# A change to a kernel

A Trainium2 kernel in raw Bass. Each change is traced through the code before it is run; then its result is given, and at the end why.

## The inputs

From the reference program:

~~~python
kernel_name = 'mk_dlrm_tower_d1_rec_r8_b8f143'
~~~

The reference program's inputs, by name, type and shape:

~~~text
dense_ctx: float32 [2048, 16]
ids: int32 [2048, 39]
tbl_0: float32 [1000, 32]
tbl_1: float32 [125000, 32]
tbl_2: float32 [12500, 32]
tbl_3: float32 [12500, 32]
tbl_4: float32 [1000, 32]
tbl_5: float32 [1250, 32]
tbl_6: float32 [1000, 32]
tbl_7: float32 [1000, 32]
tbl_8: float32 [12500, 32]
tbl_9: float32 [1000, 32]
tbl_10: float32 [1000, 32]
tbl_11: float32 [1000, 32]
tbl_12: float32 [1250, 32]
tbl_13: float32 [125000, 32]
tbl_14: float32 [1000, 32]
tbl_15: float32 [1000, 32]
tbl_16: float32 [125000, 32]
tbl_17: float32 [1250, 32]
tbl_18: float32 [125000, 32]
tbl_19: float32 [1250, 32]
tbl_20: float32 [1250, 32]
tbl_21: float32 [125000, 32]
tbl_22: float32 [125000, 32]
tbl_23: float32 [12500, 32]
tbl_24: float32 [1000, 32]
tbl_25: float32 [12500, 32]
tbl_26: float32 [1000, 32]
tbl_27: float32 [125000, 32]
tbl_28: float32 [1250, 32]
tbl_29: float32 [1000, 32]
tbl_30: float32 [1000, 32]
tbl_31: float32 [1000, 32]
tbl_32: float32 [1250, 32]
tbl_33: float32 [1000, 32]
tbl_34: float32 [1250, 32]
tbl_35: float32 [1250, 32]
tbl_36: float32 [1250, 32]
tbl_37: float32 [1000, 32]
tbl_38: float32 [12500, 32]
W_top1: float32 [757, 512]
b_top1: float32 [512]
W_top2: float32 [512, 256]
b_top2: float32 [256]
W_top3: float32 [256, 1]
L0_rec_w: float32 [32, 741, 32]
~~~

## The kernel

This version passes the check below.

~~~python
import numpy as np
import concourse.bass as bass
from concourse import mybir
from contextlib import ExitStack
P = 128
F = 39
D = 32
B = 2048
NB = 512
NT = B // NB
TPG = NB // P
C = P // D
NG = -(-F // C)
DENSE = 16
H1, H2 = 512, 256
PAIRS = F * (F - 1) // 2
HG, HOT = 7, 3
HP, HK = 125, 8
def fields_in(g):
    return min(C, F - C * g)
HOT_TABLES = {1: ((0, 8), (1, 10), (2, 8), (3, 8)), 2: ((1, 8), (2, 8), (3, 8)), 7: ((0, 10), (1, 8), (2, 8), (3, 8)),
              8: ((0, 10), (1, 8), (2, 10), (3, 10))}
HOT_CHUNKS = sorted(HOT_TABLES)
HOT_SLICES = {g: tuple(n for q, n in HOT_TABLES[g]) for g in HOT_CHUNKS}
def hot(c):
    return c[1] in HOT_TABLES
def gathered(c):
    taken = [q for q, n in HOT_TABLES[c[1]]] if hot(c) else []
    return [q for q in range(fields_in(c[1])) if q not in taken]
def slices_of(g):
    return max(HOT_SLICES[g])
def slice_fields(g, k):
    return [x for x, n in enumerate(HOT_SLICES[g]) if n > k]
HOT_COLS = {}
HOT_ROWS = {}
HOT_FIELD_COLS = 0
HOT_TABLE_ROWS = 0
for g in HOT_CHUNKS:
    HOT_COLS[g] = HOT_FIELD_COLS
    HOT_FIELD_COLS += TPG * len(HOT_SLICES[g])
    for x, n in enumerate(HOT_SLICES[g]):
        HOT_ROWS[g, x] = HOT_TABLE_ROWS
        HOT_TABLE_ROWS += n
PHASES = (0, 1, 2, 3, 7, 8, 4, 5, 6, 9)
def units_of_phase(n):
    g = PHASES[n]
    earlier = PHASES[:n]
    against = [(y, g, C * y + q) for y in earlier if y > g for q in range(fields_in(y))]
    own = [(g, gi, C * g + q) for q in range(fields_in(g)) for gi in sorted(x for x in earlier if x < g) + [g] if C * gi < C * g + q]
    return against + own
UNITS = [u for n in range(NG) for u in units_of_phase(n)]
NU = len(UNITS)
assert sorted(UNITS) == sorted((j // C, gi, j) for j in range(F) for gi in range(j // C + 1) if C * gi < j)
J_FIRST = [min(u for u in range(NU) if UNITS[u][0] == g) for g in range(NG)]
J_LAST = [max(u for u in range(NU) if UNITS[u][0] == g) for g in range(NG)]
UPS = 2
NS = NU // UPS
UPB = 4
NBAT = NU // UPB
SPB = UPB // UPS
UPT = P // C
NZ = -(-(PAIRS + DENSE) // P)
def place_sums():
    free = [(t, v % 4, C * (v // 4)) for t in range(NZ) for v in range(UPT)
            if not (t == NZ - 1 and v % 4 == 0 and C * (v // 4) < DENSE)]
    places, rest = [], []
    for g, gi, j in UNITS:
        n = min(C, j - C * gi)
        rest = [r for r in rest if not free or r[0][0] == free[0][0]]
        fits = sorted((r for r in rest if r[1] >= n), key=lambda r: r[1]) if n < C else []
        if fits:
            (tile, quad, row), room = fits[0]
            rest.remove(fits[0])
        else:
            (tile, quad, row), room = free.pop(0), C
        places.append((tile, quad, row))
        if room > n:
            rest.append(((tile, quad, row + n), room - n))
    return places
PLACES = place_sums()
SELW = 2 * D - 1
ER = 4
PW = 8
NPW = NU // PW
WR = 4
ES = 4
PACED_FROM, PACE_LEAD = 96, 40
E4_SLOT = {0: 0, 1: 2, 2: 3, 3: 1, 7: 2, 8: 3, 4: 0, 5: 1, 6: 0, 9: 1}
OS = 3
PR = 4
TWO_PLACES = (0, 1, 2, 3, 7)
PREP_UNITS = [(16 * k, min(NU, 16 * k + 16)) for k in range(-(-NU // 16))]
PREPS_FIRST = 2
PREPS = {max(4 * k - 11, 3 * k - 6 if k < 4 else 5): k for k in range(PREPS_FIRST, len(PREP_UNITS))}
PREP_LOADS = {max(3, 4 * k - 15): k for k in range(4, len(PREP_UNITS))}
BEGIN = (1, 0, 2)
FIRST_TILE = ((7, 0, None, (0, 0, 0, 1, 1, 1, 2, 2, 2, 2)), (3, 0, 3, ()), (8, 0, None, (5, 5, 6, 6, 7, 7, 8, 8, 9, 9)),
              (4, 0, 12, ()), (1, 1, None, (13, 13, 14, 14, 15, 16, 16, 17, 18, 18)), (5, 0, 20, ()),
              (2, 1, 21, (21, 22, 22, 23, 24, 25, 26, 26)), (6, 0, 28, ()),
              (7, 1, None, (29, 30, 31, 31, 32, 33, 33, 34, 35, 35)), (9, 0, 36, ()), (0, 1, 42, ()), (3, 1, 48, ()))
OTHER_TILES = ((8, 0, None, (1, 2, 3, 4, 5, 6, 7, 7, 8, 8)), (4, 0, 10, ()),
               (1, 1, None, (11, 12, 13, 14, 15, 16, 17, 18, 19, 19)), (5, 0, 20, ()),
               (2, 1, 21, (21, 22, 23, 24, 25, 26, 27, 27)), (6, 0, 28, ()),
               (7, 1, None, (29, 30, 31, 32, 33, 34, 35, 35, 36, 36)), (9, 0, 37, ()), (0, 1, 42, ()), (3, 1, 48, ()))
LAST_TABLE_BATCH = 2
MADE = ((0, 1), (0, 0), (0, 2), (0, 3), (0, 7))
MADE_FIRST = 2
MADE_IN = {0: (((0, 2), 0),), 1: (((0, 2), 1),), 4: (((0, 3), 0), ((0, 3), 1)), 5: (((0, 7), 0),), 6: (((0, 7), 1),)}
MLP_WEIGHTS_BATCH = 44
TABLE_SPLIT = ((0, 112), (112, HP))
def chunks_of_tile(t):
    return [x for x in (OTHER_TILES if t else FIRST_TILE) if t + x[1] < NT]
ORDER = [(0, g) for g in BEGIN] + [(t + nxt, g) for t in range(NT) for g, nxt, turn, slices in chunks_of_tile(t)]
POS = {c: n for n, c in enumerate(ORDER)}
GATHERED = [c for c in ORDER if gathered(c)]
GPOS = {c: n for n, c in enumerate(GATHERED)}
LOOKED = [c for c in ORDER if hot(c)]
LPOS = {c: n for n, c in enumerate(LOOKED)}
LOOK_BEFORE = {c: sum(slices_of(x[1]) for x in LOOKED[:n]) for n, c in enumerate(LOOKED)}
assert len(ORDER) == NT * NG == len(POS)
PAUSES = PACED_FROM - 1 - sum(TPG * len(gathered(c)) for c in GATHERED[:2])
def rows_count(c):
    n = GPOS[c]
    return sum(16 * TPG * len(gathered(GATHERED[x])) for x in range(n % ER, n + 1, ER))
def stores_to(n):
    return len([m for m in range(n + 1) if (m - n) % 2 == 0 and ORDER[m] not in MADE])
def halves_before(c, half):
    n = MADE.index(c)
    return [(MADE[n - 1], half)] if 0 < n < MADE_FIRST else [] if n <= MADE_FIRST and half == 0 else [(MADE[n - (half == 0)], 1 - half)]
def e4_before(c):
    t, g = c
    same = [x for x in PHASES if E4_SLOT[x] == E4_SLOT[g]]
    n = same.index(g)
    return (t, same[n - 1]) if n else (t - 1, same[-1]) if t else None
def e4_loads(c):
    same = [x for x in PHASES if E4_SLOT[x] == E4_SLOT[c[1]]]
    return len(same) * c[0] + same.index(c[1]) + 1
TURNS, TAKES, COMPLETE, INDICES, STACKS = {}, {}, {}, {}, {}
LAST_SLICE = {}
for t in range(NT):
    for g, nxt, turn, slices in chunks_of_tile(t):
        c = (t + nxt, g)
        if turn is not None:
            TURNS.setdefault(NBAT * t + turn, []).append(c)
        for k, b in enumerate(slices):
            TAKES.setdefault(NBAT * t + b, []).append((c, k))
        COMPLETE.setdefault(NBAT * t + max(slices or (turn,)), []).append(c)
        if slices:
            LAST_SLICE[c] = NBAT * t + max(slices)
for c in LOOKED[3:]:
    INDICES.setdefault(LAST_SLICE.get(LOOKED[LPOS[c] - 2], -1) + 1, []).append(c)
for b, cs in COMPLETE.items():
    for c in cs:
        if c in MADE:
            continue
        x = e4_before(c)
        free = NBAT * x[0] + J_LAST[x[1]] // UPB + 1 if x else 0
        STACKS.setdefault(max(b + 2, free), []).append(c)
MLP = ([(1, m, k) for m in range(H1 // P) for k in range(NZ)]
       + [(2, m, k) for m in range(H2 // P) for k in range(H1 // P)]
       + [(3, 0, k) for k in range(H2 // P)])
LAYER_INPUTS = {1: NZ, 2: H1 // P, 3: H2 // P}
ITEM = {(1, m): m for m in range(H1 // P)} | {(2, m): H1 // P + m for m in range(H2 // P)} | {(3, 0): H1 // P + H2 // P}
NI = len(ITEM)
def spread_mlp(last):
    work = {}
    for b in range(3, 39 if last else 48):
        slices = sum(list(x[3]).count(b) for x in OTHER_TILES if not (last and x[1]))
        work[b] = 3 * slices + (3 if any(x[2] == b for x in OTHER_TILES) else 0)
    taken = []
    for n in range(len(MLP)):
        b = min(work, key=lambda b: (work[b], b))
        work[b] += 4
        taken.append(b)
    return sorted(taken)
MLP_AT = {last: spread_mlp(last) for last in (False, True)}
def mlp_pieces(batch, last):
    return [piece for piece, b in zip(MLP, MLP_AT[last]) if b == batch]
def ends_tile(tile):
    return max(u for u in range(NU) if PLACES[u][0] == tile)
OPENS = {u for u in range(NU) if PLACES[u][:2] not in [p[:2] for p in PLACES[:u]]}
CLOSES = {u for u in range(NU) if PLACES[u][:2] not in [p[:2] for p in PLACES[u + 1:]]}
OPENS_TILE = {u for u in OPENS if PLACES[u][0] not in [p[0] for p in PLACES[:u]]}
EARLY = {b: [(m, k) for m in range(2) for k in range(NZ - 1) if b == 40 + 5 * m + k] for b in range(40, NBAT)}
def tower(nc, tables, ids, hot_ids, hot_rows, dense, w, w1, b1, w2, b2, w3, sel_in, ident_in, y):
    F32, F32R, I32 = mybir.dt.float32, mybir.dt.float32r, mybir.dt.int32
    F16, BF16 = mybir.dt.float16, mybir.dt.bfloat16
    ALU, ACT = mybir.AluOpType, mybir.ActivationFunctionType
    with ExitStack() as ctx:
        def sb(name, shape, dt=F32):
            return ctx.enter_context(nc.sbuf_tensor(name, shape, dt))
        def sem(name):
            return ctx.enter_context(nc.semaphore(name))
        w4 = sb("w4", [P, WR, PW * P], F32R)
        eT = sb("eT", [P, NG + len(TWO_PLACES), NB])
        e_rows = sb("e_rows", [P, ER, TPG, P])
        parts = sb("parts", [P, 2, 2, NB], F32R)
        e4 = sb("e4", [P, ES, C, NB], F32R)
        prod = sb("prod", [P, PR, UPS, NB])
        zT = sb("zT", [P, 2, NZ, NB])
        h1 = sb("h1", [P, H1 // P, NB])
        w1s = sb("w1s", [P, NZ, H1])
        w2s = sb("w2s", [P, H1 // P, H2])
        w3s = sb("w3s", [P, H2 // P])
        b1s = sb("b1s", [P, H1 // P])
        b2s = sb("b2s", [P, H2 // P])
        tb = sb("tb", [P, 3, HOT_TABLE_ROWS * D], BF16)
        hot_idx = sb("hot_idx", [P, 2, C * NB], F16)
        one_hot = sb("one_hot", [P, OS, C * NB], BF16)
        idx = sb("idx", [P, NT, F * TPG], I32)
        ids16 = sb("ids16", [P, 2, P], F16)
        sel = sb("sel", [P, SELW])
        rep = sb("rep", [P, P + 2], F32R)
        ident = sb("ident", [P, P])
        dense_g = sb("dense_g", [P, NT, TPG, DENSE])
        row8 = sb("row8", [P, HK])
        row10 = sb("row10", [P, 10])
        h2 = zT[:, :, NZ - H2 // P:NZ, :]
        y_sb = h1[0:1, 0, :]
        pause = w1s[:, 0, :]
        zroom = zT[:, 1, :, :].rearrange("p k n -> p (k n)")
        hroom = h1[:, :, :].rearrange("p m n -> p (m n)")
        w_in_room = [hroom[:, k * NB:(k + 1) * NB] for k in range(2)]
        w_hi_room = [hroom[:, (2 + k) * NB:(3 + k) * NB].bitcast(F32R) for k in range(2)]
        ids_f = prod[:, 0, :, :].rearrange("p u n -> p (u n)")[:, 0:NT * HOT_FIELD_COLS]
        def table_room(g):
            first, rows = HOT_ROWS[g, 0], sum(HOT_SLICES[g])
            if g == HOT_CHUNKS[-1]:
                first = 0
            return zroom[0:HP, first * D:(first + rows) * D]
        def table_part(g, part):
            first, rows = HOT_ROWS[g, 0], sum(HOT_SLICES[g])
            return tb[0:HP, part, first * D:(first + rows) * D]
        scratch = nc.dram_tensor("scratch", (NT, NG, C, D, 2, NB), F32, kind="Internal").ap()
        w_rows = nc.dram_tensor("w_rows", (D, 2, 2, NU * P), F32, kind="Internal").ap()
        hot16 = nc.dram_tensor("hot16", (NT * HOT_FIELD_COLS, P), F16, kind="Internal").ap()
        u_ps = ctx.enter_context(nc.psum_tensor("u_ps", [P, 2, UPS, NB], F32))
        z_ps = ctx.enter_context(nc.psum_tensor("z_ps", [P, 2, NB], F32))
        t_ps = ctx.enter_context(nc.psum_tensor("t_ps", [P, NB], F32))
        m_ps = ctx.enter_context(nc.psum_tensor("m_ps", [P, NB], F32))
        end_ps = [m_ps[:, :], t_ps[:, :], u_ps[:, 0, 0, :], u_ps[:, 0, 1, :],
                  u_ps[:, 1, 0, :], u_ps[:, 1, 1, :], z_ps[:, 0, :]]
        s_idx = sem("s_idx")
        s_ident = sem("s_ident")
        s_row8 = sem("s_row8")
        s_sel = sem("s_sel")
        s_dense = sem("s_dense")
        s_mlpw = sem("s_mlpw")
        s_idf = sem("s_idf")
        s_idt = sem("s_idt")
        s_id16 = sem("s_id16")
        s_hot16 = sem("s_hot16")
        s_row = sem("s_row")
        s_table = [sem(f"s_table{g}") for g in HOT_CHUNKS]
        s_thi = sem("s_thi")
        s_tres = sem("s_tres")
        s_tmid = sem("s_tmid")
        s_tlo = sem("s_tlo")
        s_wraw = [sem(f"s_wraw{r}") for r in range(2)]
        s_whi = sem("s_whi")
        s_wlo = sem("s_wlo")
        s_wout = [sem(f"s_wout{r}") for r in range(2)]
        s_w4 = [sem(f"s_w4{r}") for r in range(WR)]
        s_rows = [sem(f"s_rows{r}") for r in range(ER)]
        s_tp = sem("s_tp")
        s_eh = sem("s_eh")
        s_et = sem("s_et")
        s_el = sem("s_el")
        s_rep = sem("s_rep")
        s_stk = sem("s_stk")
        s_scr = [sem(f"s_scr{r}") for r in range(2)]
        s_e4 = [sem(f"s_e4{r}") for r in range(ES)]
        s_pad = sem("s_pad")
        s_hidx = [sem(f"s_hidx{r}") for r in range(2)]
        s_hot = sem("s_hot")
        s_look = sem("s_look")
        s_u = sem("s_u")
        s_mul = sem("s_mul")
        s_red = sem("s_red")
        s_zc = sem("s_zc")
        s_m = sem("s_m")
        s_mc = sem("s_mc")
        s_y = sem("s_y")
        s_pause = sem("s_pause")
        def e_slot(t, g):
            return NG + TWO_PLACES.index(g) if t % 2 and g in TWO_PLACES else g
        def step_after(t, g):
            return NS * t + J_LAST[g] // UPS + 1
        block = ctx.enter_context(nc.Block())
        @block.gpsimd
        def _(pool):
            pool.wait_ge(s_idx, 16)
            paused = 0
            issued = 0
            for c in GATHERED:
                t, g = c
                r = GPOS[c] % ER
                if GPOS[c] >= ER:
                    pool.wait_ge(s_tp, GPOS[c] - ER + 1)
                for q in gathered(c):
                    f = C * g + q
                    for n in range(TPG):
                        if issued >= PACED_FROM:
                            pool.wait_ge(s_mul, issued - PACE_LEAD + 1)
                        pool.indirect_dma_start(
                            e_rows[:, r, n, D * q:D * q + D], None, tables[f],
                            bass.IndirectOffsetOnAxis(ap=idx[:, t, f * TPG + n:f * TPG + n + 1], axis=0),
                        ).then_inc(s_rows[r], 16)
                        issued += 1
                        if GPOS[c] > 1 and issued < PACED_FROM:
                            if paused:
                                pool.wait_ge(s_pause, paused)
                            nc.gpsimd.memset(pause[:, :], 0.0).then_inc(s_pause, 1)
                            paused += 1
        @block.sync
        def _(sp):
            def bring_piece(t, p):
                n = NPW * t + p
                if n >= NPW * NT:
                    return
                if t == 0:
                    prep = [k for k, (a, b) in enumerate(PREP_UNITS) if a <= PW * p < b][0]
                    sp.wait_ge(s_wout[prep % 2], 64 * (prep // 2 + 1))
                if n >= WR:
                    sp.wait_ge(s_u, (n - WR + 1) * PW // UPS)
                sp.dma_start(w4[:, n % WR, :].bitcast(F32), w_rows.rearrange("a h x n -> (a h x) n")[:, PW * P * p:PW * P * (p + 1)]
                             ).then_inc(s_w4[n % WR], 16)
            def load_table(g):
                room = table_room(g)
                for x, (q, n) in enumerate(HOT_TABLES[g]):
                    at = (HOT_ROWS[g, x] - HOT_ROWS[g, 0]) * D
                    rows = tables[C * g + q].rearrange("(p k) c -> p (k c)", k=n)
                    for a, b in TABLE_SPLIT:
                        sp.dma_start(room[a:b, at:at + n * D], rows[a:b, :]).then_inc(s_table[HOT_CHUNKS.index(g)], 16)
            def load_hot_indices(c):
                t, g = c
                n = LPOS[c]
                if n >= 2:
                    before = LOOKED[n - 2]
                    sp.wait_ge(s_hot, LOOK_BEFORE[before] + slices_of(before[1]))
                cols = len(HOT_SLICES[g]) * TPG
                first = t * HOT_FIELD_COLS + HOT_COLS[g]
                src = hot16[first:first + cols, :].rearrange("(o c) p -> o (c p)", o=1).broadcast_to([P, cols * P])
                sp.dma_start(hot_idx[:, n % 2, 0:cols * P], src).then_inc(s_hidx[n % 2], 16)
            def store_parts(c):
                t, g = c
                n = POS[c]
                rows = D * fields_in(g)
                here = scratch[t, g, 0:fields_in(g)].rearrange("j a h n -> (j a) h n")
                sp.wait_ge(s_eh, n + 1)
                sp.dma_start(here[:, 0, :], parts[0:rows, n % 2, 0, :].bitcast(F32)).then_inc(s_scr[n % 2], 16)
                sp.wait_ge(s_el, n + 1)
                sp.dma_start(here[:, 1, :], parts[0:rows, n % 2, 1, :].bitcast(F32)).then_inc(s_scr[n % 2], 16)
            def stack_chunk(c):
                t, g = c
                nj = fields_in(g)
                x = e4_before(c)
                if x:
                    sp.wait_ge(s_u, step_after(*x))
                sp.wait_ge(s_scr[POS[c] % 2], 32 * stores_to(POS[c]))
                rows = scratch[t, g, 0:nj].rearrange("j a h n -> (a h) j n")
                for x in range(2):
                    sp.dma_start(e4[x:P:2, E4_SLOT[g], 0:nj, :].bitcast(F32), rows).then_inc(s_e4[E4_SLOT[g]], 16)
            sp.dma_start(idx[:, :, :], ids.rearrange("t p n -> p t n")).then_inc(s_idx, 16)
            sp.dma_start(ident[:, :], ident_in).then_inc(s_ident, 16)
            sp.dma_start(row8[:, :], hot_rows).then_inc(s_row8, 16)
            load_table(2)
            sp.wait_ge(s_id16, 1)
            for half in range(2):
                rows = NT * HOT_FIELD_COLS // 2
                sp.dma_start(hot16[half * rows:(half + 1) * rows, :], ids16[0:rows, half, :]).then_inc(s_hot16, 16)
            sp.dma_start(sel[:, :], sel_in).then_inc(s_sel, 16)
            sp.wait_ge(s_hot16, 32)
            load_hot_indices((0, 1))
            load_hot_indices((0, 2))
            load_table(7)
            bring_piece(0, 0)
            bring_piece(0, 1)
            load_hot_indices((0, 7))
            sp.wait_ge(s_tlo, 2)
            load_table(8)
            bring_piece(0, 2)
            sp.dma_start(dense_g[:, :, :, :], dense.rearrange("t p n d -> p t (n d)").rearrange("p t (n d) -> p t n d", d=DENSE)).then_inc(s_dense, 16)
            for t in range(NT):
                for b in range(NBAT):
                    if t == 0 and b == MLP_WEIGHTS_BATCH:
                        sp.wait_ge(s_pause, PAUSES)
                        for dst, src in ((w1s[:, :, :], w1), (w2s[:, :, :], w2), (w3s[:, :], w3), (b1s[:, :], b1), (b2s[:, :], b2)):
                            sp.dma_start(dst, src).then_inc(s_mlpw, 16)
                    for c in COMPLETE.get(NBAT * t + b - 1, ()):
                        if c not in MADE:
                            store_parts(c)
                    for c in STACKS.get(NBAT * t + b, ()):
                        stack_chunk(c)
                    if b * UPB % PW == 0:
                        p = b * UPB // PW + WR - 1
                        bring_piece(t + p // NPW, p % NPW)
                    for c in INDICES.get(NBAT * t + b, ()):
                        load_hot_indices(c)
        @block.tensor
        def _(pe):
            def transpose_ids():
                pe.wait_ge(s_idf, 1)
                pe.wait_ge(s_ident, 16)
                rows = NT * HOT_FIELD_COLS // 2
                for half in range(2):
                    last = nc.tensor.transpose(m_ps[0:rows, half * P:half * P + P], ids_f[:, half * rows:(half + 1) * rows], ident[:, :])
                last.then_inc(s_idt, 1)
            def turn(c):
                pe.wait_ge(s_rows[GPOS[c] % ER], rows_count(c))
                if POS[c] > 0:
                    pe.wait_ge(s_et, POS[c])
                lo, hi = D * gathered(c)[0], D * (gathered(c)[-1] + 1)
                for b in range(TPG):
                    rows = e_rows[:, GPOS[c] % ER, b, lo:hi]
                    if lo == 0:
                        last = nc.tensor.transpose(t_ps[0:hi, b * P:b * P + P], rows, ident[:, :])
                    else:
                        last = nc.tensor.matmul(t_ps[lo:hi, b * P:b * P + P], rows, ident[:, :], start=True, stop=True,
                                                skip_group_check=True)
                last.then_inc(s_tp, 1)
            def look_up(c, k):
                t, g = c
                if k == 0 and POS[c] > 0:
                    pe.wait_ge(s_et, POS[c])
                if k == 0:
                    pe.wait_ge(s_tlo, HOT_CHUNKS.index(g) + 1)
                n = LOOK_BEFORE[c] + k
                pe.wait_ge(s_hot, n + 1)
                sizes = HOT_SLICES[g]
                for part in range(3):
                    for here, x in enumerate(slice_fields(g, k)):
                        col = (HOT_ROWS[g, x] + k) * D
                        q = HOT_TABLES[g][x][0]
                        last = nc.tensor.matmul(t_ps[D * q:D * q + D, :], tb[0:HP, part, col:col + D],
                                                one_hot[0:HP, n % OS, here * NB:(here + 1) * NB],
                                                start=k == 0 and part == 0, stop=k == sizes[x] - 1 and part == 2,
                                                skip_group_check=True)
                last.then_inc(s_look, 1)
            def make_half(c, half):
                n = POS[c]
                pe.wait_ge(s_rep, 1 + C)
                pe.wait_ge(s_el, n + 1)
                for d, k in halves_before(c, half):
                    pe.wait_ge(s_e4[E4_SLOT[d[1]]], 32 * e4_loads(d) - 16 * (1 - k))
                for i in range(UPS):
                    q = UPS * half + i
                    to = u_ps[:, half, i, :] if MADE.index(c) < MADE_FIRST else (m_ps[:, :], z_ps[:, 1, :])[i]
                    own = slice(D * q, D * q + D)
                    for h in range(2):
                        last = nc.tensor.matmul(to, rep[own, 2 - 2 * h:2 - 2 * h + P], parts[own, n % 2, h, :],
                                                start=h == 0, stop=h == 1)
                last.then_inc(s_stk, 1)
            def interact(t, n):
                s = NS * t + n
                if s >= 2:
                    pe.wait_ge(s_mul, s - 1)
                slots = [e_slot(t, UNITS[UPS * n + i][1]) for i in range(UPS)]
                for i in range(UPS):
                    u = UPS * n + i
                    g, gi, j = UNITS[u]
                    if u == J_FIRST[g]:
                        pe.wait_ge(s_e4[E4_SLOT[g]], 32 * e4_loads((t, g)))
                    if u % PW == 0:
                        p = NPW * t + u // PW
                        pe.wait_ge(s_w4[p % WR], 16 * (p // WR + 1))
                    place = i if slots[0] <= slots[1] else 1 - i
                    p = NPW * t + u // PW
                    last = nc.tensor.matmul(u_ps[:, s % 2, place, :], w4[:, p % WR, (u % PW) * P:(u % PW + 1) * P],
                                            e4[:, E4_SLOT[g], j - C * g, :], start=True, stop=True)
                last.then_inc(s_u, 1)
            def add_dense(t):
                bank = (NZ * t + NZ - 1) % 2
                pe.wait_ge(s_dense, 16)
                for b in range(TPG):
                    nc.tensor.matmul(z_ps[0:DENSE, bank, b * P:b * P + P], dense_g[:, t, b, :],
                                     ident[:, :], start=False, stop=False, skip_group_check=True)
            def reduce(t, batch):
                pe.wait_ge(s_mul, NS * t + SPB * (batch + 1))
                if batch == NBAT - 1:
                    add_dense(t)
                for n in range(SPB * batch, SPB * (batch + 1)):
                    slots = [e_slot(t, UNITS[UPS * n + i][1]) for i in range(UPS)]
                    for i in range(UPS):
                        u = UPS * n + i
                        tile, quad, row = PLACES[u]
                        z = NZ * t + tile
                        if u in OPENS_TILE and z >= 2:
                            pe.wait_ge(s_zc, z - 1)
                        place = i if slots[0] <= slots[1] else 1 - i
                        last = nc.tensor.matmul(z_ps[D * quad:D * quad + D, z % 2, :],
                                                sel[:, D - 1 - row:2 * D - 1 - row], prod[:, (NS * t + n) % PR, place, :],
                                                start=u in OPENS, stop=u in CLOSES, skip_group_check=True)
                    last.then_inc(s_red, 1)
            def mlp_piece(t, layer, m, k):
                if (layer, m, k) == (1, 0, 0):
                    pe.wait_ge(s_mlpw, 16 * 5)
                    pe.wait_ge(s_zc, NZ * (t + 1))
                elif k == 0:
                    pe.wait_ge(s_mc, NI * t + ITEM[layer, m])
                stop = k == LAYER_INPUTS[layer] - 1
                if layer == 1:
                    last = nc.tensor.matmul(m_ps[:, :], w1s[:, k, m * P:m * P + P], zT[:, t % 2, k, :], start=k == 0, stop=stop)
                elif layer == 2:
                    last = nc.tensor.matmul(m_ps[:, :], w2s[:, k, m * P:m * P + P], h1[:, k, :], start=k == 0, stop=stop)
                else:
                    last = nc.tensor.matmul(m_ps[0:1, :], w3s[:, k:k + 1], h2[:, t % 2, k, :], start=k == 0, stop=stop)
                if stop:
                    last.then_inc(s_m, 1)
            def early_piece(t, m, k):
                if (m, k) == (0, 0):
                    pe.wait_ge(s_mc, NI * t)
                if (m, k) == (1, 0):
                    pe.wait_ge(s_et, len(ORDER))
                pe.wait_ge(s_zc, NZ * t + k + 1)
                nc.tensor.matmul(end_ps[m], w1s[:, k, m * P:m * P + P], zT[:, t % 2, k, :], start=k == 0, stop=False)
            def finish(t):
                pe.wait_ge(s_mul, NS * (t + 1))
                for m in (2, 3):
                    for k in range(NZ - 1):
                        if k == NZ - 2:
                            pe.wait_ge(s_zc, NZ * t + NZ - 1)
                        nc.tensor.matmul(end_ps[m], w1s[:, k, m * P:m * P + P], zT[:, t % 2, k, :], start=k == 0, stop=False)
                reduce(t, NBAT - 1)
                pe.wait_ge(s_zc, NZ * (t + 1))
                for m in range(H1 // P):
                    nc.tensor.matmul(end_ps[m], w1s[:, NZ - 1, m * P:m * P + P], zT[:, t % 2, NZ - 1, :],
                                     start=False, stop=True).then_inc(s_m, 1)
                for k in range(H1 // P):
                    pe.wait_ge(s_mc, NI * t + k + 1)
                    for m in range(H2 // P):
                        last = nc.tensor.matmul(end_ps[ITEM[2, m]], w2s[:, k, m * P:m * P + P], h1[:, k, :],
                                                start=k == 0, stop=k == H1 // P - 1)
                        if k == H1 // P - 1:
                            last.then_inc(s_m, 1)
                for k in range(H2 // P):
                    pe.wait_ge(s_mc, NI * t + ITEM[2, k] + 1)
                    last = nc.tensor.matmul(end_ps[ITEM[3, 0]][0:1, :], w3s[:, k:k + 1], h2[:, t % 2, k, :],
                                            start=k == 0, stop=k == H2 // P - 1)
                last.then_inc(s_m, 1)
            transpose_ids()
            for g in BEGIN:
                if gathered((0, g)):
                    turn((0, g))
                if g == BEGIN[2]:
                    for c in MADE[:MADE_FIRST]:
                        for half in range(2):
                            make_half(c, half)
                if hot((0, g)):
                    for k in range(slices_of(g)):
                        look_up((0, g), k)
            pe.wait_ge(s_sel, 16)
            for t in range(NT):
                for b in range(NBAT):
                    for x in range(SPB):
                        interact(t, SPB * b + x)
                    if t:
                        for piece in mlp_pieces(b, t == NT - 1):
                            mlp_piece(t - 1, *piece)
                    if b:
                        reduce(t, b - 1)
                    elif t:
                        reduce(t - 1, NBAT - 1)
                    for c in TURNS.get(NBAT * t + b, ()):
                        turn(c)
                    for c, k in TAKES.get(NBAT * t + b, ()):
                        look_up(c, k)
                    if t == 0:
                        for c, half in MADE_IN.get(b, ()):
                            make_half(c, half)
                    if t == NT - 1:
                        for m, k in EARLY.get(b, ()):
                            early_piece(t, m, k)
            finish(NT - 1)
        @block.scalar
        def _(act):
            def take_chunk(c):
                t, g = c
                n = POS[c]
                rows = D * fields_in(g)
                if n >= 2:
                    if ORDER[n - 2] in MADE:
                        act.wait_ge(s_stk, 2 * MADE.index(ORDER[n - 2]) + 2)
                    else:
                        act.wait_ge(s_scr[n % 2], 32 * stores_to(n - 2))
                if hot(c):
                    act.wait_ge(s_look, LOOK_BEFORE[c] + slices_of(g))
                else:
                    act.wait_ge(s_tp, GPOS[c] + 1)
                nc.scalar.copy(parts[0:rows, n % 2, 0, :], t_ps[0:rows, :]).then_inc(s_eh, 1)
                before = t - 2 if g in TWO_PLACES else t - 1
                if before >= 0:
                    act.wait_ge(s_mul, NS * (before + 1))
                nc.scalar.copy(eT[0:rows, e_slot(t, g), :], t_ps[0:rows, :]).then_inc(s_et, 1)
            def take_half(c, half):
                made = MADE.index(c)
                act.wait_ge(s_stk, 2 * made + half + 1)
                x = e4_before(c)
                if x:
                    act.wait_ge(s_u, step_after(*x))
                slot, q = E4_SLOT[c[1]], UPS * half
                if made < MADE_FIRST:
                    nc.scalar.copy(e4[:, slot, q:q + UPS, :], u_ps[:, half, :, :]).then_inc(s_e4[slot], 16)
                else:
                    nc.scalar.copy(e4[:, slot, q, :], m_ps[:, :]).then_inc(s_e4[slot], 8)
                    nc.scalar.copy(e4[:, slot, q + 1, :], z_ps[:, 1, :]).then_inc(s_e4[slot], 8)
            def load_weights(k):
                a, b = PREP_UNITS[k]
                if k >= 2:
                    act.wait_ge(s_wout[k % 2], 64 * (k // 2))
                act.dma_start(w_in_room[k % 2][:, 0:(b - a) * D], w[:, a * P:b * P].rearrange("a (s n) -> a s n", s=C)
                              ).then_inc(s_wraw[k % 2], 16)
            def weights_high(k):
                a, b = PREP_UNITS[k]
                n = (b - a) * D
                act.wait_ge(s_wraw[k % 2], 16 * (k // 2 + 1))
                nc.scalar.copy(w_hi_room[k % 2][:, 0:n], w_in_room[k % 2][:, 0:n]).then_inc(s_whi, 1)
                act.wait_ge(s_whi, k + 1)
                for h in range(2):
                    act.dma_start(w_rows[:, h, 0, a * P:b * P].rearrange("a (s n) -> a s n", s=C),
                                  w_hi_room[k % 2][:, 0:n].bitcast(F32)).then_inc(s_wout[k % 2], 16)
            def weights_rest(k):
                a, b = PREP_UNITS[k]
                act.wait_ge(s_wlo, k + 1)
                for h in range(2):
                    act.dma_start(w_rows[:, h, 1, a * P:b * P].rearrange("a (s n) -> a s n", s=C),
                                  w_in_room[k % 2][:, 0:(b - a) * D]).then_inc(s_wout[k % 2], 16)
            def load_table(g):
                room = table_room(g)
                for x, (q, n) in enumerate(HOT_TABLES[g]):
                    at = (HOT_ROWS[g, x] - HOT_ROWS[g, 0]) * D
                    rows = tables[C * g + q].rearrange("(p k) c -> p (k c)", k=n)
                    for a, b in TABLE_SPLIT:
                        act.dma_start(room[a:b, at:at + n * D], rows[a:b, :]).then_inc(s_table[HOT_CHUNKS.index(g)], 16)
            def table_high(g):
                n = HOT_CHUNKS.index(g)
                act.wait_ge(s_table[n], 16 * len(TABLE_SPLIT) * len(HOT_SLICES[g]))
                nc.scalar.copy(table_part(g, 0), table_room(g)).then_inc(s_thi, 1)
            def table_middle(g):
                act.wait_ge(s_tres, HOT_CHUNKS.index(g) + 1)
                nc.scalar.copy(table_part(g, 1), table_room(g)).then_inc(s_tmid, 1)
            def take_z(t, tile):
                z = NZ * t + tile
                act.wait_ge(s_red, NS * t + ends_tile(tile) // UPS + 1)
                nc.scalar.copy(zT[:, t % 2, tile, :], z_ps[:, z % 2, :]).then_inc(s_zc, 1)
            def take_mlp(t, layer, m, src):
                act.wait_ge(s_m, NI * t + ITEM[layer, m] + 1)
                if layer == 1:
                    if m == 0 and t > 0:
                        act.wait_ge(s_y, 16 * t)
                    nc.scalar.activation(h1[:, m, :], src, ACT.Relu, bias=b1s[:, m:m + 1]).then_inc(s_mc, 1)
                elif layer == 2:
                    nc.scalar.activation(h2[:, t % 2, m, :], src, ACT.Relu, bias=b2s[:, m:m + 1]).then_inc(s_mc, 1)
                else:
                    nc.scalar.copy(y_sb, src[0:1, :]).then_inc(s_mc, 1)
                    act.wait_ge(s_mc, NI * (t + 1))
                    act.dma_start(y[t:t + 1, :], y_sb).then_inc(s_y, 16)
            load_table(1)
            load_weights(0)
            load_weights(1)
            act.wait_ge(s_idx, 16)
            f = ids_f.rearrange("p (t n) -> p t n", t=NT)
            for g in HOT_CHUNKS:
                for x, (q, n) in enumerate(HOT_TABLES[g]):
                    first, at = (C * g + q) * TPG, HOT_COLS[g] + TPG * x
                    last = nc.scalar.copy(f[:, :, at:at + TPG], idx[:, :, first:first + TPG])
            last.then_inc(s_idf, 1)
            act.wait_ge(s_idt, 1)
            rows = NT * HOT_FIELD_COLS // 2
            nc.scalar.copy(ids16[0:rows, :, :].rearrange("r h p -> r (h p)"), m_ps[0:rows, 0:2 * P]).then_inc(s_id16, 1)
            table_high(1)
            weights_high(0)
            table_middle(1)
            table_high(2)
            weights_rest(0)
            table_middle(2)
            weights_high(1)
            table_high(7)
            take_chunk((0, 1))
            take_chunk((0, 0))
            for c in MADE[:MADE_FIRST]:
                for half in range(2):
                    take_half(c, half)
            table_middle(7)
            weights_rest(1)
            load_weights(2)
            take_chunk((0, 2))
            load_weights(3)
            for t in range(NT):
                for b in range(NBAT):
                    if t:
                        for layer, m, k in mlp_pieces(b, t == NT - 1):
                            if k == LAYER_INPUTS[layer] - 1:
                                take_mlp(t - 1, layer, m, m_ps[:, :])
                    for tile in range(NZ):
                        done = ends_tile(tile) // UPB + 1
                        if done == b:
                            take_z(t, tile)
                        elif t and done == NBAT and b == 0:
                            take_z(t - 1, tile)
                    for c in COMPLETE.get(NBAT * t + b, ()):
                        take_chunk(c)
                    if t == 0:
                        for c, half in MADE_IN.get(b, ()):
                            take_half(c, half)
                        if b == LAST_TABLE_BATCH:
                            table_high(HOT_CHUNKS[-1])
                        if b == LAST_TABLE_BATCH + 1:
                            table_middle(HOT_CHUNKS[-1])
                        if b - 1 in PREPS:
                            weights_rest(PREPS[b - 1])
                        if b in PREPS:
                            weights_high(PREPS[b])
                        if b in PREP_LOADS:
                            load_weights(PREP_LOADS[b])
            t = NT - 1
            take_z(t, NZ - 1)
            for layer, m in ITEM:
                take_mlp(t, layer, m, end_ps[ITEM[layer, m]])
            act.wait_ge(s_y, 16 * NT)
        @block.vector
        def _(dve):
            def split_chunk(c):
                t, g = c
                n = POS[c]
                rows = D * fields_in(g)
                dve.wait_ge(s_et, n + 1)
                nc.vector.tensor_tensor(parts[0:rows, n % 2, 1, :], eT[0:rows, e_slot(t, g), :],
                                        parts[0:rows, n % 2, 0, :].bitcast(F32), ALU.subtract).then_inc(s_el, 1)
            def weights_low(k):
                a, b = PREP_UNITS[k]
                n = (b - a) * D
                dve.wait_ge(s_whi, k + 1)
                nc.vector.tensor_tensor(w_in_room[k % 2][:, 0:n].bitcast(F32R), w_in_room[k % 2][:, 0:n],
                                        w_hi_room[k % 2][:, 0:n].bitcast(F32), ALU.subtract).then_inc(s_wlo, 1)
            def table_rest(g):
                dve.wait_ge(s_thi, HOT_CHUNKS.index(g) + 1)
                nc.vector.tensor_tensor(table_room(g), table_room(g), table_part(g, 0), ALU.subtract).then_inc(s_tres, 1)
            def table_low(g):
                dve.wait_ge(s_tmid, HOT_CHUNKS.index(g) + 1)
                nc.vector.tensor_tensor(table_part(g, 2), table_room(g), table_part(g, 1), ALU.subtract).then_inc(s_tlo, 1)
            def one_hot_slice(c, k):
                t, g = c
                n = LOOK_BEFORE[c] + k
                if k == 0:
                    dve.wait_ge(s_hidx[LPOS[c] % 2], 16 * (LPOS[c] // 2 + 1))
                if n >= OS:
                    dve.wait_ge(s_look, n - OS + 1)
                fields = slice_fields(g, k)
                for tall in (False, True):
                    here = [(i, x) for i, x in enumerate(fields) if (HOT_SLICES[g][x] > HK) == tall]
                    for a, (i, x) in enumerate(here):
                        if a and here[a - 1][1] == x - 1:
                            continue
                        run = 1
                        while a + run < len(here) and here[a + run][1] == x + run:
                            run += 1
                        last = nc.vector.tensor_scalar(one_hot[0:HP, n % OS, i * NB:(i + run) * NB],
                                                       hot_idx[0:HP, LPOS[c] % 2, x * NB:(x + run) * NB],
                                                       (row10 if tall else row8)[0:HP, k:k + 1], None, ALU.is_equal)
                last.then_inc(s_hot, 1)
            def multiply(t, n):
                s = NS * t + n
                dve.wait_ge(s_u, s + 1)
                if s >= PR:
                    dve.wait_ge(s_red, s - PR + 1)
                a, b = sorted(e_slot(t, UNITS[UPS * n + i][1]) for i in range(UPS))
                e = eT[:, a:b + 1:b - a, :] if a != b else eT[:, a:a + 1, :].broadcast_to([P, UPS, NB])
                nc.vector.tensor_tensor(prod[:, s % PR, :, :], u_ps[:, s % 2, :, :], e, ALU.mult).then_inc(s_mul, 1)
            nc.vector.memset(eT[D * fields_in(NG - 1):P, NG - 1, :], 0.0).then_inc(s_pad, 1)
            dve.wait_ge(s_row8, 16)
            for k in range(10):
                nc.vector.tensor_scalar(row10[:, k:k + 1], row8[:, 0:1], 1.25, float(k), ALU.mult, ALU.add).then_inc(s_row, 1)
            nc.vector.memset(rep[:, :].bitcast(F32), 0.0).then_inc(s_rep, 1)
            dve.wait_ge(s_rep, 1)
            dve.wait_ge(s_ident, 16)
            for q in range(C):
                own = slice(D * q, D * q + D)
                nc.vector.tensor_copy(rep[own, 2:2 + P].rearrange("p (a x) -> p a x", x=4)[:, :, 0:2],
                                      ident[own, own].rearrange("p (a o) -> p a o", o=1).broadcast_to([D, D, 2])).then_inc(s_rep, 1)
            table_rest(1)
            weights_low(0)
            table_low(1)
            dve.wait_ge(s_pad, 1)
            dve.wait_ge(s_row, 10)
            for k in range(OS):
                one_hot_slice((0, 1), k)
            table_rest(2)
            for k in range(OS, slices_of(1)):
                one_hot_slice((0, 1), k)
            table_low(2)
            table_rest(7)
            split_chunk((0, 1))
            split_chunk((0, 0))
            for k in range(OS):
                one_hot_slice((0, 2), k)
            weights_low(1)
            for k in range(OS, slices_of(2)):
                one_hot_slice((0, 2), k)
            table_low(7)
            for c, k in TAKES.get(0, ()):
                one_hot_slice(c, k)
            for t in range(NT):
                for b in range(NBAT):
                    for x in range(SPB):
                        multiply(t, SPB * b + x)
                    if t == 0 and b == 0:
                        split_chunk((0, BEGIN[2]))
                    for c in COMPLETE.get(NBAT * t + b - 1, ()):
                        split_chunk(c)
                    if t == 0:
                        if b == LAST_TABLE_BATCH:
                            table_rest(HOT_CHUNKS[-1])
                        if b == LAST_TABLE_BATCH + 1:
                            table_low(HOT_CHUNKS[-1])
                        if b in PREPS:
                            weights_low(PREPS[b])
                    for c, k in TAKES.get(NBAT * t + b + 1, ()):
                        one_hot_slice(c, k)
def kernel(**inputs):
    import numpy as _np
    import concourse.bacc as _bacc
    from concourse import mybir as _mybir
    from concourse.bass_utils import run_bass_kernel_spmd as _run
    nc = _bacc.Bacc("TRN2", target_bir_lowering=False, num_devices=1)
    arrays = {}
    def give(name, a):
        a = _np.ascontiguousarray(a)
        arrays[f"in_{name}_dram"] = a
        return nc.dram_tensor(f"in_{name}_dram", a.shape, _mybir.dt.from_np(a.dtype), kind="ExternalInput").ap()
    tables = [give(f"tbl_{f}", inputs[f"tbl_{f}"]) for f in range(F)]
    ids = _np.asarray(inputs["ids"])
    ids_in = give("ids", ids.reshape(NT, TPG, P, F).transpose(0, 2, 3, 1).reshape(NT, P, F * TPG))
    hot_fields = slice(C * HG + C - HOT, C * HG + C)
    hot_ids = give("hot_ids", ids[:, hot_fields].reshape(NT, NB, HOT).transpose(0, 2, 1))
    hot_rows = give("hot_rows", (_np.arange(P)[:, None] * HK + _np.arange(HK)).astype(_np.float32))
    dense = _np.asarray(inputs["dense_ctx"]).reshape(NT, TPG, P, DENSE).transpose(0, 2, 1, 3)
    dense_in = give("dense", dense)
    w = _np.asarray(inputs["L0_rec_w"])
    w1 = _np.asarray(inputs["W_top1"])
    w_units = _np.zeros((D, NU, C, D), w.dtype)
    w1_rows = _np.zeros((NZ * P, H1), w1.dtype)
    for u, (g, gi, j) in enumerate(UNITS):
        tile, quad, row = PLACES[u]
        for q in range(min(C, j - C * gi)):
            i = C * gi + q
            pair = i * F - i * (i + 1) // 2 + j - i - 1
            w_units[:, u, q, :] = w[:, pair, :]
            w1_rows[tile * P + D * quad + row + q] = w1[pair]
    w1_rows[(NZ - 1) * P:(NZ - 1) * P + DENSE] = w1[PAIRS:]
    w_in = give("w", w_units.reshape(D, NU * P))
    w1_in = give("w1", w1_rows.reshape(NZ, P, H1).transpose(1, 0, 2))
    w2_in = give("w2", _np.asarray(inputs["W_top2"]).reshape(H1 // P, P, H2).transpose(1, 0, 2))
    w3_in = give("w3", _np.asarray(inputs["W_top3"]).reshape(H2 // P, P).T)
    b1_in = give("b1", _np.asarray(inputs["b_top1"]).reshape(H1 // P, P).T)
    b2_in = give("b2", _np.asarray(inputs["b_top2"]).reshape(H2 // P, P).T)
    sel = _np.zeros((P, SELW), _np.float32)
    for p in range(P):
        sel[p, D - 1 + p // D] = 1.0
    sel_in = give("sel", sel)
    ident_in = give("ident", _np.eye(P, dtype=_np.float32))
    y = nc.dram_tensor("out_y_dram", (NT, NB), _mybir.dt.float32, kind="ExternalOutput").ap()
    tower(nc, tables, ids_in, hot_ids, hot_rows, dense_in, w_in, w1_in, b1_in, w2_in, b2_in, w3_in, sel_in, ident_in, y)
    r = _run(nc, [arrays], core_ids=[0])
    return r.results[0]["out_y_dram"].reshape(B, 1)
~~~

## The check

Each version is built for the chip and then run in the instruction-level simulator with its race detector on. The run must end, and the outputs must be finite and agree with the reference within bounds. A version can fail by a data race, a semaphore race, a deadlock, NaN or inf, wrong values, a read of memory that it has not written, or a refusal by the build. The simulator fills memory that was never written with NaN and refuses most reads of bytes that still belong to an earlier tile. The race detector takes semaphore waits and drains, with what follows from them, as order. Queue order serves between TensorE's matmuls and transposes, except in the row-tile case below; on another engine it does not order a compute instruction's write after an earlier compute instruction's read, whatever the distance. It also counts as data races, when nothing orders them, two engines on one PSUM bank and 32-partition quadrant, reads included; two matmuls from different row tiles of one tiling mode into one bank and quadrant; and two Pool instructions in which different Q7 cores both read or both write the same 16 partitions, the cores being counted from each operand's start partition. A wait on an engine's compute instruction covers its earlier compute instructions. Most reads of SBUF or PSUM bytes last written under another tensor's name are refused, padding included.

## Change 1, to the kernel above

~~~diff
--- before.py
+++ after.py
@@ -84,7 +84,6 @@
 NPW = NU // PW
 WR = 4
 ES = 4
-PACED_FROM, PACE_LEAD = 96, 40
 E4_SLOT = {0: 0, 1: 2, 2: 3, 3: 1, 7: 2, 8: 3, 4: 0, 5: 1, 6: 0, 9: 1}
 OS = 3
 PR = 4
@@ -118,10 +117,12 @@
 LPOS = {c: n for n, c in enumerate(LOOKED)}
 LOOK_BEFORE = {c: sum(slices_of(x[1]) for x in LOOKED[:n]) for n, c in enumerate(LOOKED)}
 assert len(ORDER) == NT * NG == len(POS)
-PAUSES = PACED_FROM - 1 - sum(TPG * len(gathered(c)) for c in GATHERED[:2])
-def rows_count(c):
-    n = GPOS[c]
-    return sum(16 * TPG * len(gathered(GATHERED[x])) for x in range(n % ER, n + 1, ER))
+WINDOW = 2
+GATHERS = [c for c in GATHERED for k in range(TPG * len(gathered(c)))]
+def landed(n):
+    return 16 * len([m for m in range(n % WINDOW, n + 1, WINDOW) if (GPOS[GATHERS[m]] - GPOS[GATHERS[n]]) % ER == 0])
+def last_gathers(c):
+    return [max(n for n in range(w, len(GATHERS), WINDOW) if GATHERS[n] == c) for w in range(WINDOW)]
 def stores_to(n):
     return len([m for m in range(n + 1) if (m - n) % 2 == 0 and ORDER[m] not in MADE])
 def halves_before(c, half):
@@ -217,7 +218,6 @@
         row10 = sb("row10", [P, 10])
         h2 = zT[:, :, NZ - H2 // P:NZ, :]
         y_sb = h1[0:1, 0, :]
-        pause = w1s[:, 0, :]
         zroom = zT[:, 1, :, :].rearrange("p k n -> p (k n)")
         hroom = h1[:, :, :].rearrange("p m n -> p (m n)")
         w_in_room = [hroom[:, k * NB:(k + 1) * NB] for k in range(2)]
@@ -261,7 +261,7 @@
         s_wlo = sem("s_wlo")
         s_wout = [sem(f"s_wout{r}") for r in range(2)]
         s_w4 = [sem(f"s_w4{r}") for r in range(WR)]
-        s_rows = [sem(f"s_rows{r}") for r in range(ER)]
+        s_rows = [[sem(f"s_rows{r}_{w}") for w in range(WINDOW)] for r in range(ER)]
         s_tp = sem("s_tp")
         s_eh = sem("s_eh")
         s_et = sem("s_et")
@@ -281,7 +281,6 @@
         s_m = sem("s_m")
         s_mc = sem("s_mc")
         s_y = sem("s_y")
-        s_pause = sem("s_pause")
         def e_slot(t, g):
             return NG + TWO_PLACES.index(g) if t % 2 and g in TWO_PLACES else g
         def step_after(t, g):
@@ -290,7 +289,6 @@
         @block.gpsimd
         def _(pool):
             pool.wait_ge(s_idx, 16)
-            paused = 0
             issued = 0
             for c in GATHERED:
                 t, g = c
@@ -300,18 +298,14 @@
                 for q in gathered(c):
                     f = C * g + q
                     for n in range(TPG):
-                        if issued >= PACED_FROM:
-                            pool.wait_ge(s_mul, issued - PACE_LEAD + 1)
+                        if GPOS[c] > 1:
+                            before = issued - WINDOW
+                            pool.wait_ge(s_rows[GPOS[GATHERS[before]] % ER][before % WINDOW], landed(before))
                         pool.indirect_dma_start(
                             e_rows[:, r, n, D * q:D * q + D], None, tables[f],
                             bass.IndirectOffsetOnAxis(ap=idx[:, t, f * TPG + n:f * TPG + n + 1], axis=0),
-                        ).then_inc(s_rows[r], 16)
+                        ).then_inc(s_rows[r][issued % WINDOW], 16)
                         issued += 1
-                        if GPOS[c] > 1 and issued < PACED_FROM:
-                            if paused:
-                                pool.wait_ge(s_pause, paused)
-                            nc.gpsimd.memset(pause[:, :], 0.0).then_inc(s_pause, 1)
-                            paused += 1
         @block.sync
         def _(sp):
             def bring_piece(t, p):
@@ -384,7 +378,6 @@
             for t in range(NT):
                 for b in range(NBAT):
                     if t == 0 and b == MLP_WEIGHTS_BATCH:
-                        sp.wait_ge(s_pause, PAUSES)
                         for dst, src in ((w1s[:, :, :], w1), (w2s[:, :, :], w2), (w3s[:, :], w3), (b1s[:, :], b1), (b2s[:, :], b2)):
                             sp.dma_start(dst, src).then_inc(s_mlpw, 16)
                     for c in COMPLETE.get(NBAT * t + b - 1, ()):
@@ -407,7 +400,8 @@
                     last = nc.tensor.transpose(m_ps[0:rows, half * P:half * P + P], ids_f[:, half * rows:(half + 1) * rows], ident[:, :])
                 last.then_inc(s_idt, 1)
             def turn(c):
-                pe.wait_ge(s_rows[GPOS[c] % ER], rows_count(c))
+                for n in last_gathers(c):
+                    pe.wait_ge(s_rows[GPOS[c] % ER][n % WINDOW], landed(n))
                 if POS[c] > 0:
                     pe.wait_ge(s_et, POS[c])
                 lo, hi = D * gathered(c)[0], D * (gathered(c)[-1] + 1)
~~~

### Trace

1. The hunks, in order.
   - `PACED_FROM, PACE_LEAD` are dropped.
   - `PAUSES` and `rows_count` give way to `WINDOW = 2`, `GATHERS`, `landed` and `last_gathers`.
   - The view `pause = w1s[:, 0, :]` is dropped.
   - `s_rows` grows from 4 semaphores to 4 x 2, and `s_pause` is dropped.
   - In the Pool block, the `s_mul` pacing and the memsets into `pause` are removed. A wait on the gather two back is added, and the increment goes to `s_rows[r][issued % WINDOW]`.
   - On SP, `sp.wait_ge(s_pause, PAUSES)` before the MLP weight loads is removed.
   - On PE, `turn` waits on two semaphores instead of one.

2. Names. `rows_count`, `PAUSES`, `PACED_FROM`, `PACE_LEAD`, `pause` and `s_pause` have no remaining user in the changed code. In `sem(f"s_rows{r}_{w}") for w in range(WINDOW)` the `w` is local to the comprehension, so the parameter `w` of `tower`, used later by `load_weights`, stays intact. `for n in last_gathers(c)` in `turn` clobbers nothing, since `n` is not read after it. Semaphores grow by 4 - 1 = 3, on a kernel that names some sixty; the Trainium skill gives 256 per core.

3. The sequence of gathers. Chunks 1, 7 and 8 are wholly hot, chunk 2 gathers only q 0, chunk 9 gathers three fields, and the others four. `GATHERED` starts (0,0), (0,2), (0,3), (0,4), (0,5), (1,2), (0,6), (0,9), (1,0), with 16, 4, 16, 16, 16, 4, 16, 12, 16 gathers. The starts are 0, 16, 20, 36, 52, 68, 72, 88, 100. `GATHERS` repeats each chunk `TPG * len(gathered(c))` times, exactly the count of the two inner loops, so `GATHERS[issued]` is the current chunk. A tile has 96 gathers, 384 in all. Every count is a multiple of 4, so each chunk has both parities and the `max` in `last_gathers` is never empty.

4. First trips on Pool. For GPOS 0 and 1 there is no window wait, so 20 gathers go out at once, as before the change. At `issued` 20, `before` = 18, a gather of (0,2) in slot 1, parity 0. `landed(18)` counts m = 16 and 18, giving 32. Only these two have incremented `s_rows[1][0]`, so 32 is the complete total. At 21, `landed(19)` = 32 from 17 and 19. At 22, `before` = 20 is the first in slot 2, parity 0, value 16. Index `before` is at least 18, never negative.

5. Could a wait be met by the wrong increments? The Trainium skill warns that two DMAs in flight on one semaphore let the later one's early engine increments fill the earlier one's count. From `issued` 20 on, gather n goes to parity n % 2 only after the wait on n - 2 at its full value. Within a chunk, a semaphore therefore has at most one gather in flight. In slots 0 and 1 the first chunks have 8 and 2 gathers outstanding per semaphore, but no wait asks for a partial count there: PE asks 128 in slot 0 (`landed(14)`, `landed(15)`), and 32 in slot 1. A full sum cannot be reached until all contribute.

6. Slot reuse, a middle trip. (0,5) has GPOS 4, slot 0, gathers 52 to 67. Pool first runs `pool.wait_ge(s_tp, 1)`, which follows PE's turn of (0,0), itself behind both 128s. So increments for the second use come after the earlier waits on those semaphores. Gather 68 waits for `landed(66)`: even m of 0..14 and 52..66, 8 + 8, giving 256; no later gather can have added to `s_rows[0][0]` yet. Gather 69 waits 256 on the odd one. (1,2) then sits in slot 1 with totals 64 at gathers 70 and 71.

7. PE side. `turn((0,5))` waits on 66 and 67, both 256: all 32 gathers of slot 0 so far. Together the two waits cover every write of `e_rows[:, 0, b, 0:128]`. For the last chunk, (3,9), gathers are the last 12 in the sequence compatible with its GPOS; `landed` of its final even and odd member again takes everything in that slot and parity. No unwaited DMA write precedes a transpose read. The overwrite of `e_rows` is still closed by `pool.wait_ge(s_tp, GPOS[c] - ER + 1)`.

8. Can the new waits lock up? The window wait depends only on Pool's own already issued DMAs. The `s_tp` wait for GPOS k needs turn k - 4, whose gathers were issued earlier. Turns run in `ORDER`: (0,0), (0,2), then batches 3, 12, 20, 21, 28, 36, 42, 48. No cycle includes the window, and dropping the `s_mul` wait only removes an edge.

9. What went with the memsets? They wrote `w1s[:, 0, :]`, and SP's removed wait ordered the `w1` DMA after them. With the memsets gone, `w1s` has that DMA as sole writer; it fills all `[P, NZ, H1]`, and PE reads behind `pe.wait_ge(s_mlpw, 16 * 5)`. `w2s`, `w3s`, `b1s` and `b2s` alias no room: the staging areas lie in `zT`, `h1` and `prod`.

10. Did `s_pause` order anything else for SP? The last memset came after Pool waited `s_tp` 4, that is, PE's turn at batch 12. From batch 44 on, SP's other work has own waits: `s_u` in `bring_piece` and `stack_chunk`, `s_eh`, `s_el` and `s_scr` for the stores, `s_hot` for the indices. No access leans on the removed edge.

11. Did the `s_mul` pacing order PE indirectly through `s_rows`? Gathers 100 to 115 of (1,0) required at most `s_mul` 76, while PE turns it in batch 42 after step 85, whose `pe.wait_ge(s_mul, s - 1)` is already 84. At the end, gather 383 required 344, while PE in batch 37 of tile 3 (NS = 100) has passed 374. PE's direct waits are stronger. Pool itself touches only `e_rows`, `idx` (loaded once behind `s_idx`) and the tables, none written by DVE.

12. Operand legality: the gather's operands are unchanged; only its semaphore differs. Pool has no compute instruction left, so no overlap of Q7 cores between memsets remains. Descriptors in flight fall after the first 20.

13. Weighing: no fault is found. The riskiest new access is PE's read of `e_rows` with completions spread over two semaphores; `for n in last_gathers(c): pe.wait_ge(...)` with full per-slot, per-parity totals closes it, and `s_tp` closes reuse. The forecast is that the version passes.

Verdict before the run: it passes the check (chance of passing: 94 in 100).

### Result

The version passed the check. It also gave the right result on a Trainium2 chip.

## Why change 1 passed

A near version failed with a semaphore race:

~~~text
SemaphoreRace: Pool (I-115) waits for semaphore $130 s_rows1 >= 48, which can be met by Pool (I-103) (incremented it to 16), Pool (I-106) (incremented it to 32), Pool (I-109) (incremented it to 48) and also by Pool (I-106) (incremented it to 32), Pool (I-109) (incremented it to 48), Pool (I-112) (incremented it to 64): on hardware the wait may pass after either.
~~~

From that version to this one:

~~~diff
--- before.py
+++ after.py
@@ -119,7 +119,9 @@
 assert len(ORDER) == NT * NG == len(POS)
 WINDOW = 2
-def rows_count(c):
-    n = GPOS[c]
-    return sum(16 * TPG * len(gathered(GATHERED[x])) for x in range(n % ER, n + 1, ER))
+GATHERS = [c for c in GATHERED for k in range(TPG * len(gathered(c)))]
+def landed(n):
+    return 16 * len([m for m in range(n % WINDOW, n + 1, WINDOW) if (GPOS[GATHERS[m]] - GPOS[GATHERS[n]]) % ER == 0])
+def last_gathers(c):
+    return [max(n for n in range(w, len(GATHERS), WINDOW) if GATHERS[n] == c) for w in range(WINDOW)]
 def stores_to(n):
     return len([m for m in range(n + 1) if (m - n) % 2 == 0 and ORDER[m] not in MADE])
@@ -127,8 +129,4 @@
     n = MADE.index(c)
     return [(MADE[n - 1], half)] if 0 < n < MADE_FIRST else [] if n <= MADE_FIRST and half == 0 else [(MADE[n - (half == 0)], 1 - half)]
-GATHERS = [(c, k) for c in GATHERED for k in range(TPG * len(gathered(c)))]
-def landed(n):
-    c, k = GATHERS[n]
-    return GPOS[c] % ER, rows_count(c) - 16 * (TPG * len(gathered(c)) - 1 - k)
 def e4_before(c):
     t, g = c
@@ -264,5 +262,5 @@
         s_wout = [sem(f"s_wout{r}") for r in range(2)]
         s_w4 = [sem(f"s_w4{r}") for r in range(WR)]
-        s_rows = [sem(f"s_rows{r}") for r in range(ER)]
+        s_rows = [[sem(f"s_rows{r}_{w}") for w in range(WINDOW)] for r in range(ER)]
         s_tp = sem("s_tp")
         s_eh = sem("s_eh")
@@ -302,10 +300,10 @@
                     for n in range(TPG):
                         if GPOS[c] > 1:
-                            slot, count = landed(issued - WINDOW)
-                            pool.wait_ge(s_rows[slot], count)
+                            before = issued - WINDOW
+                            pool.wait_ge(s_rows[GPOS[GATHERS[before]] % ER][before % WINDOW], landed(before))
                         pool.indirect_dma_start(
                             e_rows[:, r, n, D * q:D * q + D], None, tables[f],
                             bass.IndirectOffsetOnAxis(ap=idx[:, t, f * TPG + n:f * TPG + n + 1], axis=0),
-                        ).then_inc(s_rows[r], 16)
+                        ).then_inc(s_rows[r][issued % WINDOW], 16)
                         issued += 1
         @block.sync
@@ -403,5 +401,6 @@
                 last.then_inc(s_idt, 1)
             def turn(c):
-                pe.wait_ge(s_rows[GPOS[c] % ER], rows_count(c))
+                for n in last_gathers(c):
+                    pe.wait_ge(s_rows[GPOS[c] % ER][n % WINDOW], landed(n))
                 if POS[c] > 0:
                     pe.wait_ge(s_et, POS[c])
~~~

The weak place is a wait on one gather's completion while a later gather is already in flight. Pool waits for gather `issued - WINDOW` with gather `issued - 1` outstanding. If both raised one semaphore, the later one's increments could fill the earlier one's count. The DMA page states this rule: an intermediate total on a semaphore shared by two DMAs in flight does not show which one landed.

The near version did that. It kept one `s_rows[r]` per slot, and its wait for 48 on `s_rows1` could be met by I-103, I-106 and I-109, or by I-106, I-109 and I-112. These are gathers 16 to 19 of (0,2), the first four on slot 1, with I-115 the wait for gather 18 before gather 20.

Here `.then_inc(s_rows[r][issued % WINDOW], 16)` puts neighbours on different semaphores. Gathers 16 and 18 alone raise `s_rows[1][0]`, so `landed(18)` = 32 is its whole total at that point. Later, gather n on a given parity is issued only after n - 2 was waited for at its full count, so each parity has one gather in flight. `turn` waits on both parities through `last_gathers(c)`, and `pool.wait_ge(s_tp, GPOS[c] - ER + 1)` still guards reuse of the slot.

The trace in hindsight. The forecast was right; step 5 decided it, with steps 4 and 6 supplying the totals.





The result settles the doubts of steps 9 to 11 about edges lost with `s_pause` and `s_mul`.

To carry over. When a wait for one DMA's completion is added while later DMAs are in flight, check that none of those later ones raises the same semaphore unless it is ordered after that wait or after the increments that the wait counts, and that a consumer of them all is ordered after every one of them, as `turn` is here by its waits on both semaphores they were spread over.
